# A change to a kernel

A Trainium2 kernel in raw Bass. Each change is traced through the code before it is run; then its result is given, and at the end why.

## The inputs

From the reference program:

~~~python
kernel_name = 'mk_adj_ffn_d1_adj_r2_20ecc3'
~~~

The reference program's inputs, by name, type and shape:

~~~text
x: float32 [128, 128, 128]
adj: float32 [128, 128, 128]
L0_gnn_e_weight: float32 [128, 128]
L0_gnn_Wx: float32 [128, 128]
L0_gnn_Wh: float32 [128, 128]
L0_gnn_b: float32 [128]
L0_ffn_gate_w: float32 [128, 16]
L0_ffn_gate_b: float32 [16]
L0_ffn_w1: float32 [16, 128, 256]
L0_ffn_b1: float32 [16, 256]
L0_ffn_w2: float32 [16, 256, 128]
L0_ffn_b2: float32 [16, 128]
L0_ffn_gamma: float32 [128]
L0_ffn_beta: float32 [128]
~~~

## The kernel

This version passes the check below. Parts that the changes do not touch are left out, as marked.

~~~python
from contextlib import ExitStack
import concourse.bass as bass
from concourse import mybir
F32 = mybir.dt.float32
BF16 = mybir.dt.bfloat16
I32 = mybir.dt.int32
U32 = mybir.dt.uint32
ALU = mybir.AluOpType
ACT = mybir.ActivationFunctionType
AX_X = mybir.AxisListType.X
P = 128
QUAD = 4
NQ = P // QUAD
SLOTS = 8
UN = 4
PAIR = 2 * QUAD
NPAIR = NQ // 2
GNN_EPS = 1e-7
LN_EPS = 1e-5
C_MEAN, C_RSTD, C_W1, C_W2, C_TOKEN, C_POS1, C_POS2, C_SPARE = range(P, P + 8)
W_A = P + 8
C_Z, C_Y = P + 8, P + 8 + P
W_B = C_Y + P
NOWHERE = 1 << 20
ROOT_1 = (3 / 8) ** 0.2
ROOT_0 = (3 / 8 * ROOT_1) ** 0.2
ROOT_BITS = 1594523507.0
def build(nc, x, adj, eW, Wx, Wh, b, gate_w, gate_b, w1, b1, w2, b2, gamma, beta, out):
    NE, _, F = w1.shape
    NBLK = P + NE
    NQUAD = NBLK // QUAD
    RING = 12
    NIT = NBLK + 8
    NIN = NBLK + 4
    PAIRS = NE // 2
    REGION = P * P + 2 * P
    TAIL = PAIRS * REGION
    SHIFT = 4096
    ROWS = TAIL + NE * P
    with ExitStack() as ctx:
        def sb(name, shape, dt=F32):
            return ctx.enter_context(nc.sbuf_tensor(name, shape, dt))
        front = ExitStack()
        def fsb(name, shape, dt=F32):
            return front.enter_context(nc.sbuf_tensor(name, shape, dt))
        def sem(name):
            return ctx.enter_context(nc.semaphore(name))
        bank = [ctx.enter_context(nc.psum_tensor(f"bank{i}", [P, 512], F32)) for i in range(8)]
        ps_agg = bank[0:2]
        ps_rnn = bank[2:4]
        ps_ht, ps_xt, ps_lg = bank[4], bank[5], bank[6]
        ident = sb("ident", [P, P])
        mhalf = sb("mhalf", [P, 2 * QUAD])
# ... lines 54 to 94 left out
        Wh_sb = fsb("Wh_sb", [P, P])
        bcol = fsb("bcol", [P, 1])
        gw_sb = fsb("gw_sb", [P, NE])
        gb_bc = fsb("gb_bc", [P, NE])
        eWcT = fsb("eWcT", [P, P])
        Ec = fsb("Ec", [P, P])
        gwc = fsb("gwc", [P, NE])
        xq = fsb("xq", [P, SLOTS, QUAD * P])
        aq = fsb("aq", [P, SLOTS, QUAD * P])
        xs = fsb("xs", [P, 2, QUAD * P])
        AX = fsb("AX", [P, P, P])
        HT = fsb("HT", [P, 2, QUAD * P])
        x2r = fsb("x2r", [P, UN, QUAD * P])
        st = fsb("st", [P, SLOTS, QUAD, W_A])
        dd = fsb("dd", [P, 2, PAIR])
        ex = fsb("ex", [P, 2, PAIR])
        den = fsb("den", [P, 2, PAIR])
        unit = fsb("unit", [P, 1])
        hot = fsb("hot", [P, 2, (QUAD + 1) * 2 * NE], BF16)
        picked = fsb("picked", [P, QUAD * 2, NE])
        x1T = fsb("x1T", [P, 2, QUAD * P])
        bnb = fsb("bnb", [P, SLOTS, QUAD, 6])
        mv = fsb("mv", [P, SLOTS, QUAD, 2])
        nrm = fsb("nrm", [P, SLOTS, QUAD])
        sc = fsb("sc", [P, 5, 2 * QUAD])
        scq = fsb("scq", [P, SLOTS, QUAD])
        bnb2 = fsb("bnb2", [P, 2, QUAD, 6])
        ve2 = fsb("ve2", [P, 2, PAIR])
        root_y = fsb("root_y", [P, 2, PAIR])
        root_a = fsb("root_a", [P, 2, PAIR])
        root_b = fsb("root_b", [P, 2, PAIR])
        lgs = fsb("lgs", [P, 2, PAIR, NE])
        mx8 = fsb("mx8", [P, 2, PAIR, 8])
        ix8 = fsb("ix8", [P, 2, PAIR, 8], U32)
        s_ld = [sem(f"s_ld{i}") for i in range(SLOTS)]
        s_x2 = [sem(f"s_x2{i}") for i in range(UN)]
        s_w = sem("s_w")
        s_const = sem("s_const")
        s_scq = sem("s_scq")
        s_prep = sem("s_prep")
        s_prepe = sem("s_prepe")
        s_bn = sem("s_bn")
        s_st = sem("s_st")
        s_pc = sem("s_pc")
        s_xs = sem("s_xs")
        s_m1 = sem("s_m1")
        s_ae = sem("s_ae")
        s_rn = sem("s_rn")
        s_th = sem("s_th")
        s_ht = sem("s_ht")
        s_x1 = sem("s_x1")
        s_b2 = sem("s_b2")
        s_v2 = sem("s_v2")
        s_pr = sem("s_pr")
        s_r2 = sem("s_r2")
        s_root = sem("s_root")
        s_keep = sem("s_keep")
        s_xt = sem("s_xt")
        s_xe = sem("s_xe")
        s_lg = sem("s_lg")
        s_l1 = sem("s_l1")
        s_l2 = sem("s_l2")
        s_mx = sem("s_mx")
        s_ix = sem("s_ix")
        s_kt = sem("s_kt")
        s_fill = sem("s_fill")
        s_fv = sem("s_fv")
        s_sct = [sem(f"s_sct{i}") for i in range(SLOTS)]
        s_dd, s_ex, s_w1, s_hot, s_tok, s_cnt, s_pos, s_sel, s_red, s_d, s_den, s_chain = (
            sem("s_" + k) for k in ("dd", "ex", "w1", "hot", "tok", "cnt", "pos", "sel", "red", "d", "den", "chain"))
        padded, starts, tables = sem("padded"), sem("starts"), sem("tables")
        padded_b, coded, s_row = sem("padded_b"), sem("coded"), sem("s_row")
        r_w, r_c, r_pool, r_b2, w2_ok = (sem(k) for k in ("r_w", "r_c", "r_pool", "r_b2", "w2_ok"))
        dram_a = nc.dram_tensor("rows_by_first", [ROWS, W_A], F32)
        dram_b = nc.dram_tensor("rows_by_second", [ROWS, W_B], F32)
        x_bt = x.rearrange("b l d -> l b d")
        a_bt = adj.rearrange("b l m -> l b m")
        block = front.enter_context(nc.Block())
        def hold(eng, semaphore, value):
            value = value if isinstance(value, int) else eng.to_reg(value)
            eng.wait_ge(s_const, 1)
            eng.wait_ge(semaphore, value)
        regs = {}
        def numbers(eng, table, most=NE - 1):
            n = regs[id(eng)] = regs.get(id(eng), 0) + 1
            four = [eng.alloc_register(f"expert{n}_{j}") for j in range(QUAD)]
            eng.reg_load(four, table)
            return [bass.RuntimeValue.of_register_unchecked(k).with_bounds(min_val=0, max_val=most) for k in four]
        def pad(eng, e0):
            for e in (e0, e0 + 4):
                for row in numbers(eng, padi[0:1, e:e + 4], ROWS - P):
                    eng.dma_start(dram_a.ap()[bass.ds(row, P), :], filler[:, 0:W_A]).then_inc(padded, 16)
        def pad_b(eng):
            for e in range(0, NE, 4):
                for row in numbers(eng, padi[0:1, NE + e:NE + e + 4], ROWS - P):
                    eng.dma_start(dram_b.ap()[bass.ds(row, P), :], filler[:, :]).then_inc(padded_b, 16)
        limit = {}
        def scatter(dst, idx, src, n):
            return nc.gpsimd.indirect_dma_start(dst, bass.IndirectOffsetOnAxis(ap=idx, axis=0), src, None,
                                                bounds_check=limit[n], oob_is_err=False)
        def beyond(q, n):
            return not (isinstance(q, int) and q < n)
        def quads(eng, body, n=UN):
            for u in range(n):
                body(u, u)
            with eng.Fori(1, NQ // n) as J:
                for u in range(n):
                    body(n * J + u, u)
        @block.sync
        def _(sp):
            for dst, src in ((eW_sb[:, :], eW), (Wx_sb[:, :], Wx), (Wh_sb[:, :], Wh),
                             (gw_sb[:, :], gate_w), (bcol[:, :], b.rearrange("(u o) -> u o", o=1)),
                             (gb_bc[:, :], gate_b.rearrange("(o e) -> o e", o=1).broadcast_to([P, NE]))):
                sp.dma_start(dst, src).then_inc(s_w, 16)
            def batches(q, u):
                if beyond(q, SLOTS):
                    sp.wait_ge(s_m1, q - SLOTS + 1)
                sp.dma_start(xq[:, u, :].rearrange("p (b d) -> p b d", b=QUAD),
                             x_bt[:, bass.ds(QUAD * q, QUAD), :]).then_inc(s_ld[u], 16)
                sp.dma_start(aq[:, u, :].rearrange("p (b d) -> p b d", b=QUAD),
                             a_bt[:, bass.ds(QUAD * q, QUAD), :]).then_inc(s_ld[u], 16)
            def tiles(q, u):
                if beyond(q, UN):
                    sp.wait_ge(s_x1, q - UN + 1)
                sp.dma_start(x2r[:, u, :].rearrange("p (i d) -> p i d", i=QUAD),
                             x[:, bass.ds(QUAD * q, QUAD), :]).then_inc(s_x2[u], 16)
            def filled(dst, w, n):
                return sp.dma_start(dst.rearrange("(i p) w -> p i w", p=P),
                                    filler[:, 0:w].rearrange("p (o w) -> p o w", o=1).broadcast_to([P, n, w]))
            quads(sp, batches, SLOTS)
            for u in range(UN):
                tiles(u, u)
# ... lines 227 to 235 left out
            for c in range(2):
                sp.dma_start(W1b[:, :, F + c], b1.rearrange("e (c f) -> c f e", c=2)[c],
                             allow_slow_non_contiguous=True).then_inc(r_w, 16)
            for dst, src in ((gm_bc, gamma), (bt_bc, beta)):
                sp.dma_start(dst[:, :], src.rearrange("(o e) -> o e", o=1).broadcast_to([P, P])).then_inc(r_w, 16)
            with sp.Fori(2, NQ // UN) as J:
                for u in range(UN):
                    tiles(UN * J + u, u)
# ... lines 244 to 246 left out
        def _(pool):
# ... lines 248 to 255 left out
            pool.wait_ge(s_pc, 2)
            g.tensor_scalar(center[:, :], ident[:, :], -1.0 / P, None, ALU.add).then_inc(s_const, 1)
            g.memset(filler[:, :], 0.0).then_inc(s_pc, 1)
            pool.wait_ge(s_pc, 3)
# ... lines 260 to 263 left out
            def scale(q, u):
# ... lines 265 to 268 left out
                g.tensor_tensor(sc[:, 1, :], mv[:, u - 1:u + 1, :, 1].rearrange("p u j -> p (u j)"), eps_ln[:, :], ALU.add)
                g.tensor_scalar(sc[:, 0, :], nrm[:, u - 1:u + 1, :].rearrange("p u j -> p (u j)"), GNN_EPS, None,
                                ALU.max).then_inc(s_pc, 1)
                pool.wait_ge(s_pc, n + 1)
                g.tensor_tensor(sc[:, 2, :], sc[:, 0, :], sc[:, 1, :], ALU.mult).then_inc(s_pc, 1)
                pool.wait_ge(s_pc, n + 2)
                g.tensor_tensor(sc[:, 3, :], sc[:, 0, :], sc[:, 2, :], ALU.mult).then_inc(s_pc, 1)
                pool.wait_ge(s_pc, n + 3)
                if beyond(q, SLOTS):
                    pool.wait_ge(s_xs, q - SLOTS + 1)
                g.tensor_tensor(scq[:, u - 1:u + 1, :].rearrange("p u j -> p (u j)"), sc[:, 3, :], mhalf[:, :],
                                ALU.pow).then_inc(s_scq, 2)
            def send(q, u):
                hold(pool, s_tok, q + 1)
                pool.wait_ge(s_w1, q // 2 + 1)
                hold(pool, s_d, q + 1)
                for j in range(QUAD):
                    scatter(dram_a.ap(), st[:, u, j, C_POS1:C_POS1 + 1].bitcast(I32), st[:, u, j, :],
                            ROWS).then_inc(s_sct[u], 16)
            quads(pool, scale, SLOTS)
            pool.wait_ge(s_row, 1)
            for n in (P * P, ROWS):
# ... lines 291 to 297 left out
            g.iota(iota_e[:, :], [[0, 2 * QUAD], [1, NE]], base=0, channel_multiplier=0,
                   allow_small_or_imprecise_dtypes=True)
            ends = posr[:, 1, QUAD, :].rearrange("p (r k o) -> p r k o", r=2, o=2)
            g.iota(ends[:, :, :, 0], [[0, 2], [REGION, PAIRS]], base=0, channel_multiplier=0,
                   allow_small_or_imprecise_dtypes=True)
            g.iota(ends[:, :, :, 1], [[0, 2], [-REGION, PAIRS]], base=1 - REGION, channel_multiplier=0,
                   allow_small_or_imprecise_dtypes=True).then_inc(r_pool, 1)
            g.iota(tok[:, :], [[1, P]], base=0, channel_multiplier=P).then_inc(r_pool, 1)
            pool.wait_ge(r_pool, 5)
            g.tensor_copy(base[:, :], posr[:, 1, QUAD, :]).then_inc(r_c, 1)
            def rest():
                g.iota(iota_b[:, :], [[P, 2]], base=0, channel_multiplier=1,
                       allow_small_or_imprecise_dtypes=True)
                g.memset(et_pe[:, :, :], 0)
                g.memset(et_act[:, :, :], 0)
                g.memset(sel[:, :, :], 0.0).then_inc(r_pool, 1)
                pool.wait_ge(r_pool, 6)
                for k in range(3):
                    g.affine_select(out=sel[:, :, :], in_=sel[:, :, :], compare_op=ALU.not_equal, fill=1.0,
                                    base=-NE * k, pattern=[[-1, NE], [0, P]],
                                    channel_multiplier=1).then_inc(r_pool, 1)
                    pool.wait_ge(r_pool, 7 + k)
            rest()
            for q in range(NQ):
                send(q, q % SLOTS)
        @block.tensor
        def _(pe):
            mm = nc.tensor.matmul
            pe.wait_ge(s_w, 16 * 6)
            pe.wait_ge(s_const, 1)
            mm(bank[7][:, 0:P], eW_sb[:, :], center[:, :], start=True, stop=True).then_inc(s_prep, 1)
            pe.wait_ge(s_prepe, 1)
            mm(bank[7][:, P:2 * P], eWcT[:, :], Wx_sb[:, :], start=True, stop=True)
            mm(bank[7][:, 2 * P:2 * P + NE], center[:, :], gw_sb[:, :], start=True, stop=True).then_inc(s_prep, 1)
            pe.wait_ge(s_prepe, 2)
            def agg(q, u):
                pe.wait_ge(s_xs, q + 1)
                if beyond(q, 2):
                    pe.wait_ge(s_ae, q - 1)
                for j in range(QUAD):
                    i = mm(ps_agg[u % 2][:, j * P:(j + 1) * P], xs[:, u % 2, j * P:(j + 1) * P],
                           aq[:, u, j * P:(j + 1) * P], start=True, stop=True)
                i.then_inc(s_m1, 1)
            def turn_h(q, u):
                if beyond(q, 1):
                    pe.wait_ge(s_x1, q)
                for j in range(QUAD):
                    i = nc.tensor.transpose(ps_ht[:, j * P:(j + 1) * P], HT[:, u % 2, j * P:(j + 1) * P], ident[:, :])
                i.then_inc(s_ht, 1)
            def turn_x(q, u):
                pe.wait_ge(s_x1, q + 1)
                if beyond(q, 1):
                    pe.wait_ge(s_xe, q)
                for j in range(QUAD):
                    i = nc.tensor.transpose(ps_xt[:, j * P:(j + 1) * P], st[:, u % SLOTS, j, 0:P],
                                            ident[:, :])
                i.then_inc(s_xt, 1)
            def logits(q, u):
                pe.wait_ge(s_xe, q + 1)
                if beyond(q, 2):
                    pe.wait_ge(s_l1, q // 2)
                for j in range(QUAD):
                    c = (u % 2 * QUAD + j) * NE
                    i = mm(ps_lg[:, c:c + NE], x1T[:, u % 2, j * P:(j + 1) * P], gwc[:, :],
                           start=True, stop=True)
                i.then_inc(s_lg, 1)
            def count(q, u):
                pe.wait_ge(s_hot, q + 1)
                if beyond(q, 2):
                    pe.wait_ge(s_pos, q - 1)
                o, w = ps_agg[u % 2], 2 * NE
                m = hot[:, u % 2, w:]
                mm(o[:, 0:5 * w], ones[:, :], hot[:, u % 2, :], start=True, stop=False, skip_group_check=True)
                mm(o[:, 0:4 * w], tri[:, :], m, start=False, stop=False, skip_group_check=True)
                for k in range(3, 0, -1):
                    i = mm(o[:, (5 - k) * w:5 * w], ones[:, :], m[:, 0:k * w], start=False, stop=k == 1,
                           skip_group_check=True)
                i.then_inc(s_cnt, 1)
            def fresh(q, u):
                return mm(ps_rnn[u % 2][:, :], Ec[:, :], AX[:, bass.ds(QUAD * q, QUAD), :], start=True, stop=True,
                          skip_group_check=True)
            def steps(q, u):
                for k in range(QUAD):
                    if k or beyond(q, 1):
                        pe.wait_ge(s_th, QUAD * q + k)
                        h = (u if k else u - 1) % 2
                        mm(ps_rnn[u % 2][:, k * P:(k + 1) * P], Wh_sb[:, :],
                           HT[:, h, ((k - 1) % QUAD) * P:((k - 1) % QUAD + 1) * P], start=False, stop=True,
                           skip_group_check=True).then_inc(s_rn, 1)
                    if k == 0 and not (isinstance(q, int) and q == NQ - 1):
                        fresh(q + 1, u + 1)
                    if k == 1 and beyond(q, 1):
                        turn_h(q - 1, u - 1)
                    if k == 1 and beyond(q, 2):
                        logits(q - 2, u - 2)
                    if k == 2 and beyond(q, 4):
                        count(q - 4, u - 4)
                    if k == 3 and beyond(q, 1):
                        turn_x(q - 1, u - 1)
            quads(pe, agg, SLOTS)
            pe.wait_ge(s_ae, NQ)
            fresh(0, 0).then_inc(s_rn, 1)
            for q in range(NQ):
                steps(q, q % SLOTS)
            pe.wait_ge(s_th, P)
            turn_h(NQ - 1, UN - 1)
            logits(NQ - 2, UN - 2)
            count(NQ - 4, UN - 4)
            turn_x(NQ - 1, SLOTS - 1)
            logits(NQ - 1, UN - 1)
            for n in range(3, 0, -1):
                count(NQ - n, UN - n)
            pe.wait_ge(coded, 1)
            for r in range(2):
                for c in range(2):
                    k = 2 * r + c
                    i = mm(bank[7][0:1, k * P:(k + 1) * P], code[:, r, c:c + 1], ident[:, :], start=True, stop=True)
            i.then_inc(coded, 1)
        @block.scalar
        def _(act):
            a = nc.scalar.activation
            act.wait_ge(s_prep, 1)
            nc.scalar.copy(eWcT[:, :], bank[7][:, 0:P]).then_inc(s_prepe, 1)
            act.wait_ge(s_prep, 2)
            nc.scalar.copy(Ec[:, :], bank[7][:, P:2 * P])
            nc.scalar.copy(gwc[:, :], bank[7][:, 2 * P:2 * P + NE]).then_inc(s_prepe, 1)
            def scaled(q, u):
                act.wait_ge(s_scq, q + 1)
                act.wait_ge(s_ld[u], 32 * (q - u) // SLOTS + 32)
                if beyond(q, 2):
                    act.wait_ge(s_m1, q - 1)
                for j in range(QUAD):
                    i = a(xs[:, u % 2, j * P:(j + 1) * P], xq[:, u, j * P:(j + 1) * P], ACT.Identity,
                          scale=scq[:, u, j:j + 1])
                i.then_inc(s_xs, 1)
            def agg_out(q, u):
                act.wait_ge(s_m1, q + 1)
                nc.scalar.copy(AX[:, :, bass.ds(QUAD * q, QUAD)],
                               ps_agg[u % 2][:, :].rearrange("p (b t) -> p t b", b=QUAD)).then_inc(s_ae, 1)
            def first(q, u):
                scaled(q, u)
                if beyond(q, 1):
                    agg_out(q - 1, u - 1)
            def x1T_out(q, u):
                act.wait_ge(s_xt, q + 1)
                if beyond(q, 2):
                    act.wait_ge(s_lg, q - 1)
                nc.scalar.copy(x1T[:, u % 2, :], ps_xt[:, :]).then_inc(s_xe, 1)
            def exps(p):
                act.wait_ge(s_dd, p + 1)
                if p > 1:
                    act.wait_ge(s_w1, p - 1)
                a(ex[:, p % 2, :], dd[:, p % 2, :], ACT.Exp).then_inc(s_ex, 1)
            def sums(p):
                act.wait_ge(s_ex, p + 1)
                a(den[:, p % 2, :], ex[:, p % 2, :], ACT.Identity, bias=unit[:, :]).then_inc(s_den, 1)
            def tokens(q, u):
                if not beyond(q, 1):
                    act.wait_ge(r_pool, 5)
                if beyond(q, SLOTS):
                    act.wait_ge(s_sct[u % SLOTS], 64 * (q - u % SLOTS) // SLOTS)
                nc.scalar.copy(st[:, u % SLOTS, :, C_TOKEN].bitcast(I32),
                               tok[:, bass.ds(QUAD * q, QUAD)]).then_inc(s_tok, 1)
            def steps(q, u):
                for k in range(QUAD):
                    if k == 0 and beyond(q, 2):
                        act.wait_ge(s_ht, q - 1)
                    act.wait_ge(s_rn, QUAD * q + k + 1)
                    a(HT[:, u % 2, k * P:(k + 1) * P], ps_rnn[u % 2][:, k * P:(k + 1) * P], ACT.Tanh,
                      bias=bcol[:, :]).then_inc(s_th, 1)
                    if k == 0 and beyond(q, 2):
                        x1T_out(q - 2, u - 2)
                    if k == 1 and q % 2 == 0 and q > 3:
                        exps(q // 2 - 2)
                        sums(q // 2 - 2)
                    if k == 0:
                        tokens(q, u)
                    if k == 2:
                        w2_mean(q)
                    if k == 3:
                        w2_centre(q)
            w2v = W2[:, :, :, :].rearrange("p e c f -> p (e c) f")
            def w2_mean(q):
                if isinstance(q, int) and q == 0:
                    act.wait_ge(r_b2, 16 * 4)
                else:
                    hold(act, w2_ok, 2 * q)
                a(w2junk[:, :], w2v[:, bass.ds(q, 1), :].rearrange("p o f -> p (o f)"), ACT.Identity, scale=-1.0 / P,
                  accum_out=w2m[:, bass.ds(q, 1)]).then_inc(w2_ok, 1)
            def w2_centre(q):
                hold(act, w2_ok, 2 * q + 1)
                w = w2v[:, bass.ds(q, 1), :].rearrange("p o f -> p (o f)")
                a(w, w, ACT.Identity, bias=w2m[:, bass.ds(q, 1)]).then_inc(w2_ok, 1)
            quads(act, first, SLOTS)
            agg_out(NQ - 1, UN - 1)
            for q in range(NQ):
                steps(q, q % SLOTS)
            x1T_out(NQ - 2, UN - 2)
            x1T_out(NQ - 1, UN - 1)
            for p in range(NPAIR - 2, NPAIR):
                exps(p)
                sums(p)
            act.wait_ge(starts, 1)
            pad(act, 8)
        @block.vector
        def _(dve):
            v = nc.vector
            def stats(q, u):
                dve.wait_ge(s_ld[u], 32 * (q - u) // SLOTS + 32)
                if beyond(q, SLOTS):
                    dve.wait_ge(s_scq, q - u % 2 - SLOTS + 2)
                for j in range(QUAD):
                    i = v.bn_stats(bnb[:, u, j, :], xq[:, u, j * P:(j + 1) * P])
                i.then_inc(s_bn, 1)
                dve.wait_ge(s_bn, q + 1)
                v.tensor_reduce(nrm[:, u, :], aq[:, u, :].rearrange("p (b d) -> p b d", b=QUAD), AX_X, ALU.add)
                for j in range(QUAD):
                    i = v.bn_aggr(mv[:, u, j, :], bnb[:, u, j, :])
                i.then_inc(s_st, 1)
            def tile_a(q, u):
                dve.wait_ge(s_ht, q + 1)
                dve.wait_ge(s_x2[u % UN], 16 * (q - u % UN) // UN + 16)
                if beyond(q, SLOTS):
                    dve.wait_ge(s_sct[u], 64 * (q - u) // SLOTS)
                v.tensor_tensor(st[:, u, :, 0:P], ps_ht[:, :].rearrange("p (i d) -> p i d", i=QUAD),
                                x2r[:, u % UN, :].rearrange("p (i d) -> p i d", i=QUAD), ALU.add).then_inc(s_x1, 1)
            def tile_b(q, u):
                dve.wait_ge(s_x1, q + 1)
                for j in range(QUAD):
                    i = v.bn_stats(bnb2[:, u % 2, j, :], st[:, u, j, 0:P])
                i.then_inc(s_b2, 1)
            def tile_b2(q, u):
                hold(dve, s_b2, q + 1)
                for j in range(QUAD):
                    i = v.bn_aggr(st[:, u, j, C_MEAN:C_RSTD + 1], bnb2[:, u % 2, j, :])
                i.then_inc(s_pr, 1)
            def two(p, c):
                s = 2 * p % SLOTS
                return st[:, s:s + 2, :, c].rearrange("p u j -> p (u j)")
            def tile_b3(p):
                dve.wait_ge(s_pr, 2 * p + 2)
                if p > 1:
                    dve.wait_ge(s_r2, p - 1)
                v.tensor_scalar(ve2[:, p % 2, :], two(p, C_RSTD), LN_EPS, None, ALU.add).then_inc(s_v2, 1)
            def root_0(p):
                dve.wait_ge(s_v2, p + 1)
                v.tensor_scalar(root_y[:, p % 2, :].bitcast(I32), ve2[:, p % 2, :].bitcast(I32), -0.5, ROOT_BITS,
                                ALU.mult, ALU.add).then_inc(s_root, 1)
            def square(n):
                def part(p):
                    h = p % 2
                    dve.wait_ge(s_root, 8 * p + 4 * n + 1)
                    v.tensor_tensor(root_a[:, h, :], root_y[:, h, :], root_y[:, h, :], ALU.mult).then_inc(s_root, 1)
                return part
            def against(n):
                def part(p):
                    h = p % 2
                    dve.wait_ge(s_root, 8 * p + 4 * n + 2)
                    v.tensor_tensor(root_b[:, h, :], root_a[:, h, :], ve2[:, h, :], ALU.mult).then_inc(s_root, 1)
                return part
            def inner(n, scale):
                def part(p):
                    h = p % 2
                    dve.wait_ge(s_root, 8 * p + 4 * n + 3)
                    v.scalar_tensor_tensor(out=root_a[:, h, :], in0=root_b[:, h, :], scalar=-10 / 3 * scale ** 2,
                                           in1=root_b[:, h, :], op0=ALU.add, op1=ALU.mult).then_inc(s_root, 1)
                return part
            def outer(n, scale):
                def part(p):
                    h = p % 2
                    dve.wait_ge(s_root, 8 * p + 4 * n + 4)
                    y = root_y[:, h, :]
                    i = v.scalar_tensor_tensor(out=two(p, C_RSTD) if n else y, in0=root_a[:, h, :],
                                               scalar=5 * scale ** 4, in1=y, op0=ALU.add, op1=ALU.mult)
                    i.then_inc(s_r2 if n else s_root, 1)
                return part
            sq_0, ag_0, in_0, ou_0 = square(0), against(0), inner(0, ROOT_0), outer(0, ROOT_0)
            sq_1, ag_1, in_1, ou_1 = square(1), against(1), inner(1, ROOT_1), outer(1, ROOT_1)
            def gate_1(p):
                s = 2 * p % SLOTS
                dve.wait_ge(s_lg, 2 * p + 2)
                dve.wait_ge(s_r2, p + 1)
                v.tensor_tensor(lgs[:, p % 2, :, :], ps_lg[:, 0:PAIR * NE].rearrange("p (i e) -> p i e", i=PAIR),
                                st[:, s:s + 2, :, C_RSTD:C_RSTD + 1].rearrange("p u j o -> p (u j) o")
                                .broadcast_to([P, PAIR, NE]), ALU.mult).then_inc(s_l1, 1)
            def gate_2(p):
                h = p % 2
                dve.wait_ge(s_l1, p + 1)
                v.tensor_tensor(lgs[:, h, :, :], lgs[:, h, :, :],
                                gb_bc[:, :].rearrange("p (o e) -> p o e", o=1).broadcast_to([P, PAIR, NE]),
                                ALU.add).then_inc(s_l2, 1)
            def gate_3(p):
                h = p % 2
                if p > 1:
                    dve.wait_ge(s_hot, 2 * p - 2)
                dve.wait_ge(s_l2, p + 1)
                for j in range(PAIR):
                    i = v.max(mx8[:, h, j, :], lgs[:, h, j, :])
                i.then_inc(s_mx, 1)
            def apart(p):
                h = p % 2
                dve.wait_ge(s_mx, p + 1)
                if p > 1:
                    dve.wait_ge(s_ex, p - 1)
                v.tensor_tensor(dd[:, h, :], mx8[:, h, :, 1], mx8[:, h, :, 0], ALU.subtract).then_inc(s_dd, 1)
            def gate_4(q, u):
                h = q // 2 % 2
                dve.wait_ge(s_mx, q // 2 + 1)
                for j in range(q % 2 * QUAD, q % 2 * QUAD + QUAD):
                    i = v.max_index(ix8[:, h, j, :], mx8[:, h, j, :], lgs[:, h, j, :])
                i.then_inc(s_ix, 1)
            def gate_5(q, u):
                j = q % 2 * QUAD
                dve.wait_ge(s_ix, q + 1)
                if beyond(q, 2):
                    dve.wait_ge(s_cnt, q - 1)
                v.tensor_tensor(hot[:, u % 2, 2 * NE:].rearrange("p (j r e) -> p j r e", j=QUAD, r=2),
                                ix8[:, q // 2 % 2, j:j + QUAD, 0:2].rearrange("p j (r o) -> p j r o", o=1)
                                .broadcast_to([P, QUAD, 2, NE]),
                                iota_e[:, :].rearrange("p (j r e) -> p j r e", j=QUAD, r=2),
                                ALU.is_equal).then_inc(s_hot, 1)
            def soft_2(p):
                dve.wait_ge(s_den, p + 1)
                v.reciprocal(two(p, C_W1), den[:, p % 2, :]).then_inc(s_red, 1)
            def soft_3(p):
                dve.wait_ge(s_red, p + 1)
                v.tensor_tensor(two(p, C_W2), two(p, C_W1), ex[:, p % 2, :], ALU.mult).then_inc(s_w1, 1)
            def place_1(q, u):
                h = u % 2
                dve.wait_ge(s_cnt, q + 1)
                if beyond(q, 1):
                    dve.wait_ge(s_sel, q)
                v.tensor_tensor(posr[:, h, :, :],
                                ps_agg[h][:, 0:(QUAD + 1) * 2 * NE].rearrange("p (j k) -> p j k", j=QUAD + 1),
                                posr[:, 1 - h, QUAD:QUAD + 1, :].broadcast_to([P, QUAD + 1, 2 * NE]),
                                ALU.add).then_inc(s_pos, 1)
            def place_2(q, u):
                h = u % 2
                dve.wait_ge(s_pos, q + 1)
                if beyond(q, 1):
                    dve.wait_ge(s_d, q)
                v.tensor_tensor(picked[:, :, :], posr[:, h, 0:QUAD, :].rearrange("p j (r e) -> p (j r) e", r=2),
                                hot[:, h, 2 * NE:].rearrange("p (k e) -> p k e", e=NE), ALU.mult).then_inc(s_sel, 1)
            def place_3(q, u):
                dve.wait_ge(s_sel, q + 1)
                v.tensor_reduce(st[:, u, :, C_POS1:C_POS2 + 1].bitcast(I32),
                                picked[:, :, :].rearrange("p (j r) e -> p j r e", r=2), AX_X, ALU.max,
                                apply_absolute_value=True).then_inc(s_d, 1)
            n = [0]
            def link(i):
                n[0] += 1
                i.then_inc(s_chain, 1)
                dve.wait_ge(s_chain, n[0])
            quads(dve, stats, SLOTS)
            dve.wait_ge(s_w, 16 * 6)
            dve.wait_ge(r_b2, 16 * 4)
            B = 3 * NE
            link(v.memset(b2s[:, :], 0.0))
            link(v.tensor_reduce(b2m[0:B, :], b2k[0:B, :], AX_X, ALU.add))
            link(v.tensor_scalar(b2m[0:B, :], b2m[0:B, :], -1.0 / P, None, ALU.mult))
            link(v.tensor_scalar(b2k[0:B, :], b2k[0:B, :], b2m[0:B, :], None, ALU.add))
            link(v.tensor_copy(b2hi[0:B, :], b2k[0:B, :]))
            link(v.tensor_tensor(b2k[0:B, :], b2k[0:B, :], b2hi[0:B, :], ALU.subtract))
            link(v.tensor_copy(b2mid[0:B, :], b2k[0:B, :]))
            link(v.tensor_tensor(b2k[0:B, :], b2k[0:B, :], b2mid[0:B, :], ALU.subtract))
            link(v.tensor_copy(b2lo[0:B, :], b2k[0:B, :]))
            link(v.tensor_copy(b2s[0:B, :], b2lo[0:B, :]))
            link(v.tensor_copy(b2s[0:2 * NE, :], b2mid[0:2 * NE, :]))
            link(v.tensor_copy(b2s[0:NE, :], b2hi[0:NE, :]))
            dve.wait_ge(r_c, 1)
            link(v.memset(hot[:, :, 0:2 * NE], 0.0))
            def one(part, q):
                if 0 <= q < NQ:
                    part(q, q % SLOTS)
            def pair(part, p):
                if 0 <= p < NPAIR:
                    part(p)
            def odd(t):
                p = (t - 3) // 2
                one(tile_a, t - 1)
                one(tile_b, t - 1)
                pair(gate_1, p)
                one(tile_b2, t - 1)
                pair(gate_2, p)
                one(place_1, t - 4)
                pair(gate_3, p)
                one(place_2, t - 4)
                pair(apart, p)
# ... lines 686 to 688 left out
            def even(t):
# ... lines 690 to 709 left out
                pair(ou_1, p)
            for t in range(0, NQ + 4, 2):
                even(t)
                odd(t + 1)
            dve.wait_ge(s_d, NQ)
            final = posr[:, (NQ - 1) % 2, QUAD, :]
            pads = padi[:, :].rearrange("p (k o) -> p k o", o=2)
            ends = final[0:1, :].rearrange("p (k o) -> p k o", o=2)
            v.tensor_copy(pads[:, :, 0], ends[:, :, 0])
            v.tensor_scalar(pads[:, :, 1], ends[:, :, 1], -1.0, float(1 - P), ALU.mult, ALU.add).then_inc(starts, 1)
            link(v.memset(zeros[:, :], 0.0))
            link(v.memset(stride[:, :, :, :], float(SHIFT)))
            link(v.tensor_tensor(cnt[:, :], final, base[:, :], ALU.subtract))
            link(v.tensor_scalar(cnti[:, :], cnt[:, :], float(P - 1), None, ALU.add))
            link(v.tensor_scalar(nbi[:, :], cnti[:, :], 7, None, ALU.arith_shift_right))
            link(v.tensor_copy(nb[:, :, :].rearrange("p r e -> p (r e)"), nbi[:, :]))
            for r in range(2):
                link(v.tensor_tensor_scan(iend[:, r, :], nb[:, r, :], zeros[:, :], 0.0, ALU.add, ALU.add))
            halves = nb[:, :, :].rearrange("p r (k o) -> p r k o", o=2)
            link(v.tensor_tensor(stride[:, :, :, 0], halves[:, :, :, 0], halves[:, :, :, 1], ALU.add))
            link(v.tensor_scalar(stride[:, :, :, 0], stride[:, :, :, 0], -1.0, float(REGION // P + SHIFT), ALU.mult,
                                 ALU.add))
            every = [P, 2, 2, NE]
# ... lines 733 to 735 left out
            link(v.tensor_tensor(past[:, :, :, :], past[:, :, :, :],
                                 stride[:, :, :, :].rearrange("p r (c k) o -> p r c (k o)", c=1).broadcast_to(every), ALU.mult))
            link(v.tensor_reduce(code[:, :, :], past[:, :, :, :], AX_X, ALU.add))
            v.tensor_tensor(code[:, :, :], code[:, :, :],
# ... lines 740 to 742 left out
            link(v.tensor_copy(vi[:, :, :], bank[7][0:1, :].rearrange("p (r i) -> p r i", r=2)[:, :, 0:NIN]))
            link(v.tensor_scalar(ei[:, :, :], vi[:, :, :], SHIFT.bit_length() - 1, None, ALU.arith_shift_right))
            v.tensor_scalar(si[:, :, :], vi[:, :, :], SHIFT - 1, None, ALU.bitwise_and)
            v.tensor_scalar(et_act[:, :, 0:NIN], ei[:, :, :], NE - 1, None, ALU.min)
            link(v.tensor_scalar(et_pe[:, :, 2:NIN + 2], ei[:, :, :], NE - 1, None, ALU.min))
            v.tensor_scalar(sti[:, :, :], si[:, :, :], float(P), None, ALU.mult).then_inc(tables, 1)
        front.close()
        R = sb("R", [P, RING, QUAD, W_B])
# ... lines 751 to 768 left out
        def loads_of(r, G, u):
            return 64 * (G - u) // RING + 64
        with nc.Block() as block:
            def passes(eng, body):
                for r in range(2):
                    n = NQUAD // RING
                    for u in range(RING):
                        body(r, u, u + NQUAD * r, u, False)
                    with eng.Fori(1, n - 1) as J:
                        for u in range(RING):
                            body(r, RING * J + u, RING * J + u + NQUAD * r, u, False)
                    for u in range(RING):
                        q = NQUAD - RING + u
                        body(r, q, q + NQUAD * r, u, u == RING - 1)
            @block.sync
            def _(sp):
                def quad(r, q, G, u, last):
                    if not (isinstance(G, int) and G < RING):
                        sp.wait_ge(e_sc[u], 64 * (G - u) // RING)
                    rows = numbers(sp, sti[0:1, r, bass.ds(QUAD * q, QUAD)], ROWS - P)
                    for j, row in enumerate(rows):
                        if r == 0:
                            sp.dma_start(R[:, u, j, 0:W_A], dram_a.ap()[bass.ds(row, P), :]).then_inc(e_ld[u], 16)
                        else:
                            sp.dma_start(R[:, u, j, :], dram_b.ap()[bass.ds(row, P), :]).then_inc(e_ld[u], 16)
                sp.wait_ge(tables, 1)
                for u in range(SLOTS):
                    sp.wait_ge(s_sct[u], 64 * NQ // SLOTS)
                sp.wait_ge(s_fill, 32)
                sp.wait_ge(padded, 16 * NE)
                for r in range(2):
                    if r == 0:
                        for u in range(RING):
                            quad(r, u, u, u, False)
                        pad_b(sp)
                    else:
                        sp.wait_ge(padded_b, 16 * NE)
                        for u in range(RING):
                            sp.wait_ge(e_sc[u], 64 * NQUAD // RING)
                    with sp.Fori(1 - r, NQUAD // RING) as J:
                        for u in range(RING):
                            quad(r, RING * J + u, RING * J + u + NQUAD * r, u, False)
                for u in range(RING):
                    sp.wait_ge(e_sc[u], 64 * 2 * NQUAD // RING)
            @block.gpsimd
            def _(pool):
                g = nc.gpsimd
                def quad(r, q, G, u, last):
                    for j in range(QUAD):
                        if r == 0:
# ... lines 819 to 822 left out
                            scatter(dram_b.ap(), R[:, u, j, C_POS2:C_POS2 + 1].bitcast(I32), R[:, u, j, :],
                                    ROWS).then_inc(e_sc[u], 16)
                        else:
                            if j == 0:
                                hold(pool, e_fin, G - NQUAD + 1)
# ... lines 828 to 831 left out
            def _(pe):
                mm = nc.tensor.matmul
                pe.wait_ge(r_w, 16 * 5)
                pe.wait_ge(r_pool, 9)
                pe.wait_ge(w2_ok, 2 * NQ)
                pe.wait_ge(tables, 1)
                def turn(r, G, u):
                    if r:
                        pe.wait_ge(e_ld[u], loads_of(r, G, u))
                    else:
                        pe.wait_ge(e_z, G + 1)
                    if not (isinstance(G, int) and G < 1):
                        pe.wait_ge(e_xe, G)
                    for j in range(QUAD):
                        i = nc.tensor.transpose(ps_z[:, j * P:(j + 1) * P], R[:, u, j, C_Z:C_Y],
                                                ident[:, :])
                    i.then_inc(e_zt, 1)
                def first(G, u, h):
                    if h == 0:
                        pe.wait_ge(e_xe, G + 1)
                    pe.wait_ge(e_wc, 2 * G + h + 1)
                    for c in range(2):
                        for j in range(2 * h, 2 * h + 2):
                            i = mm(ps_h[c][h][:, (j % 2) * P:(j % 2 + 1) * P], wr[:, u % 2, j, c * P:(c + 1) * P],
                                   xT[:, u % 2, j * P:(j + 1) * P], start=True, stop=True)
                    i.then_inc(e_h, 1)
                def second(r, G, h, e):
# ... lines 859 to 864 left out
                    for k in range(2):
                        o = ps_o[h][:, k * P:(k + 1) * P]
                        mm(o, sel[:, bass.ds(e[k], 1), :].rearrange("p o m -> p (o m)"), b2s[:, :], start=True,
                           stop=False, skip_group_check=True)
                        for c in range(2):
                            i = mm(o, hs[:, h, c, k * P:(k + 1) * P],
                                   W2[:, bass.ds(e[k], 1), c, :].rearrange("p o f -> p (o f)"), start=False,
                                   stop=c == 1, skip_group_check=True)
                    i.then_inc(e_o, 1)
                def experts(r, q):
                    return numbers(pe, et_pe[0:1, r, bass.ds(QUAD * q, QUAD)])
                def quad(r, q, G, u, last):
                    start = isinstance(q, int) and q == 0
                    if start:
                        turn(r, G, u)
                    first(G, u, 0)
                    e = experts(r, q)
                    if not start:
                        second(r, G - 1, 1, e[0:2])
                    first(G, u, 1)
                    if not last:
                        turn(r, G + 1, (u + 1) % RING)
# ... lines 887 to 891 left out
            def _(act):
# ... lines 893 to 895 left out
                def turn_out(G, u):
                    act.wait_ge(e_zt, G + 1)
                    nc.scalar.copy(xT[:, u % 2, :], ps_z[:, :]).then_inc(e_xe, 1)
                def weights(r, q, G, u, j, e):
                    if j == 0 and not (isinstance(G, int) and G < 2):
                        act.wait_ge(e_h, 2 * G - 2)
                        if r == 0 or (isinstance(q, int) and q < 2):
                            act.wait_ge(e_r0, 2 * G - 2)
                        act.wait_ge(e_r1, 2 * G - 2)
                    i = nc.scalar.copy(wr[:, u % 2, j, :], W1b[:, bass.ds(e, 1), :].rearrange("p o f -> p (o f)"))
                    if j % 2:
                        i.then_inc(e_wc, 1)
                def relu(r, G, u, h):
                    n = 2 * G + h
                    act.wait_ge(e_h, n + 1)
                    if not (isinstance(G, int) and G < 1):
                        act.wait_ge(e_o, n - 1)
                    for c in range(2) if r else range(1, 2):
                        for k in range(2):
                            i = a(hs[:, h, c, k * P:(k + 1) * P], ps_h[c][h][:, k * P:(k + 1) * P], ACT.Relu,
                                  bias=wr[:, u % 2, 2 * h + k, F + c:F + c + 1])
                    i.then_inc(e_r1, 1)
                def root(G):
                    n = G - NQUAD
                    act.wait_ge(e_ve, n + 1)
                    if not (isinstance(n, int) and n < 1):
                        act.wait_ge(e_rs, n)
                    a(fsd[:, :], fve[:, :], ACT.Sqrt).then_inc(e_sd, 1)
                def experts(r, q):
                    return numbers(act, et_act[0:1, r, bass.ds(QUAD * q, QUAD)])
# ... lines 926 to 948 left out
            def _(dve):
                v = nc.vector
                dve.wait_ge(r_w, 16 * 5)
                def zed(r, G, u):
                    dve.wait_ge(e_ld[u], loads_of(r, G, u))
                    for j in range(QUAD):
                        i = v.tensor_scalar(R[:, u, j, C_Z:C_Y], R[:, u, j, 0:P],
                                            R[:, u, j, C_MEAN:C_MEAN + 1], R[:, u, j, C_RSTD:C_RSTD + 1],
                                            ALU.subtract, ALU.mult)
                    i.then_inc(e_z, 1)
                def relu(G, u, h):
                    n = 2 * G + h
                    dve.wait_ge(e_h, n + 1)
                    if not (isinstance(G, int) and G < 1):
                        dve.wait_ge(e_o, n - 1)
                    for k in range(2):
                        i = v.tensor_scalar(hs[:, h, 0, k * P:(k + 1) * P], ps_h[0][h][:, k * P:(k + 1) * P],
                                            wr[:, u % 2, 2 * h + k, F:F + 1], 0.0, ALU.add, ALU.max)
                    i.then_inc(e_r0, 1)
                def share(r, G, u, h):
                    dve.wait_ge(e_o, 2 * G + h + 1)
                    w = C_W2 if r else C_W1
                    for k in range(2):
                        j = 2 * h + k
                        y = R[:, u, j, C_Y:W_B]
                        i = v.scalar_tensor_tensor(out=y, in0=ps_o[h][:, k * P:(k + 1) * P],
                                                   scalar=R[:, u, j, w:w + 1],
                                                   in1=y if r else R[:, u, j, C_Z:C_Y], op0=ALU.mult,
                                                   op1=ALU.add)
                    i.then_inc(e_acc, 1)
                def norm_a(G, u):
# ... lines 980 to 989 left out
                    dve.wait_ge(e_ag, m + 1)
                    v.tensor_scalar(fve[:, :], fmv[:, :, 1], LN_EPS, None, ALU.add).then_inc(e_ve, 1)
                def norm_b(G, u):
                    m = G - NQUAD
                    y = R[:, u, :, C_Y:W_B]
                    v.tensor_tensor(y, y, gm_bc[:, :].rearrange("p (o d) -> p o d", o=1).broadcast_to([P, QUAD, P]),
                                    ALU.mult).then_inc(e_f1, 1)
                    dve.wait_ge(e_sd, m + 1)
                    v.reciprocal(frs[:, :], fsd[:, :]).then_inc(e_rs, 1)
# ... lines 999 to 1005 left out
                def add_beta(G, u):
                    dve.wait_ge(e_z, G + 1)
                    x1 = R[:, u, :, 0:P]
                    v.tensor_tensor(x1, x1, bt_bc[:, :].rearrange("p (o d) -> p o d", o=1).broadcast_to([P, QUAD, P]),
                                    ALU.add).then_inc(e_beta, 1)
# ... lines 1011 to 1035 left out
_INS = ['x', 'adj', 'L0_gnn_e_weight', 'L0_gnn_Wx', 'L0_gnn_Wh', 'L0_gnn_b', 'L0_ffn_gate_w', 'L0_ffn_gate_b',
        'L0_ffn_w1', 'L0_ffn_b1', 'L0_ffn_w2', 'L0_ffn_b2', 'L0_ffn_gamma', 'L0_ffn_beta']
def kernel(**inputs):
# ... lines 1039 to 1044 left out
    for name in _INS:
        a = _np.ascontiguousarray(inputs[name])
        arrays[f"in_{name}_dram"] = a
        args.append(nc.dram_tensor(f"in_{name}_dram", a.shape, _mybir.dt.from_np(a.dtype), kind="ExternalInput").ap())
    args.append(nc.dram_tensor("out_0_dram", inputs['x'].shape, F32, kind="ExternalOutput").ap())
# ... lines 1050 to 1053 left out
~~~

## The check

Each version is built for the chip and then run in the instruction-level simulator with its race detector on. The run must end, and the outputs must be finite and agree with the reference within bounds. A version can fail by a data race, a semaphore race, a deadlock, NaN or inf, wrong values, a read of memory that it has not written, or a refusal by the build. The simulator fills memory that was never written with NaN and refuses most reads of bytes that still belong to an earlier tile.

## Change 1, to the kernel above

~~~diff
--- before.py
+++ after.py
@@ -15,6 +15,7 @@
 UN = 4
 PAIR = 2 * QUAD
 NPAIR = NQ // 2
+LATE = 2
 GNN_EPS = 1e-7
 LN_EPS = 1e-5
 C_MEAN, C_RSTD, C_W1, C_W2, C_TOKEN, C_POS1, C_POS2, C_SPARE = range(P, P + 8)
@@ -137,6 +138,7 @@
         s_st = sem("s_st")
         s_pc = sem("s_pc")
         s_xs = sem("s_xs")
+        s_xl = sem("s_xl")
         s_m1 = sem("s_m1")
         s_ae = sem("s_ae")
         s_rn = sem("s_rn")
@@ -330,8 +332,11 @@
             mm(bank[7][:, P:2 * P], eWcT[:, :], Wx_sb[:, :], start=True, stop=True)
             mm(bank[7][:, 2 * P:2 * P + NE], center[:, :], gw_sb[:, :], start=True, stop=True).then_inc(s_prep, 1)
             pe.wait_ge(s_prepe, 2)
-            def agg(q, u):
-                pe.wait_ge(s_xs, q + 1)
+            def agg(q, u, late=False):
+                if late:
+                    pe.wait_ge(s_xl, q + LATE - NQ + 1)
+                else:
+                    pe.wait_ge(s_xs, q + 1)
                 if beyond(q, 2):
                     pe.wait_ge(s_ae, q - 1)
                 for j in range(QUAD):
@@ -394,9 +399,19 @@
                         count(q - 4, u - 4)
                     if k == 3 and beyond(q, 1):
                         turn_x(q - 1, u - 1)
-            quads(pe, agg, SLOTS)
+            for u in range(SLOTS):
+                agg(u, u)
+            with pe.Fori(1, NQ // SLOTS - 1) as J:
+                for u in range(SLOTS):
+                    agg(SLOTS * J + u, u)
+            for q in range(NQ - SLOTS, NQ):
+                agg(q, q % SLOTS, q >= NQ - LATE)
             pe.wait_ge(s_ae, NQ)
-            fresh(0, 0).then_inc(s_rn, 1)
+            for k in range(QUAD):
+                i = mm(ps_rnn[0][:, k * P:(k + 1) * P], Ec[:, :], AX[:, k:k + 1, :].rearrange("p o b -> p (o b)"),
+                       start=k == 0, stop=True, skip_group_check=True)
+                if k == 0:
+                    i.then_inc(s_rn, 1)
             for q in range(NQ):
                 steps(q, q % SLOTS)
             pe.wait_ge(s_th, P)
@@ -438,6 +453,17 @@
                 scaled(q, u)
                 if beyond(q, 1):
                     agg_out(q - 1, u - 1)
+            def rounds(n):
+                for u in range(n):
+                    first(u, u)
+                with act.Fori(1, NQ // n - 1) as J:
+                    for u in range(n):
+                        first(n * J + u, u)
+                for q in range(NQ - n, NQ):
+                    if q < NQ - LATE:
+                        first(q, q % n)
+                    else:
+                        agg_out(q - 1, q - 1)
             def x1T_out(q, u):
                 act.wait_ge(s_xt, q + 1)
                 if beyond(q, 2):
@@ -488,7 +514,7 @@
                 hold(act, w2_ok, 2 * q + 1)
                 w = w2v[:, bass.ds(q, 1), :].rearrange("p o f -> p (o f)")
                 a(w, w, ACT.Identity, bias=w2m[:, bass.ds(q, 1)]).then_inc(w2_ok, 1)
-            quads(act, first, SLOTS)
+            rounds(SLOTS)
             agg_out(NQ - 1, UN - 1)
             for q in range(NQ):
                 steps(q, q % SLOTS)
@@ -649,6 +675,13 @@
                 i.then_inc(s_chain, 1)
                 dve.wait_ge(s_chain, n[0])
             quads(dve, stats, SLOTS)
+            for q in range(NQ - LATE, NQ):
+                dve.wait_ge(s_scq, q + 1)
+                dve.wait_ge(s_m1, q - 1)
+                for j in range(QUAD):
+                    i = v.tensor_scalar(xs[:, q % 2, j * P:(j + 1) * P], xq[:, q % SLOTS, j * P:(j + 1) * P],
+                                        scq[:, q % SLOTS, j:j + 1], None, ALU.mult)
+                i.then_inc(s_xl, 1)
             dve.wait_ge(s_w, 16 * 6)
             dve.wait_ge(r_b2, 16 * 4)
             B = 3 * NE
~~~

### Trace

**Step 1. The hunks in diff order.**
- `LATE = 2` is a new constant.
- `s_xl` is a new semaphore.
- `agg` takes `late`, which chooses between waiting on `s_xl` and on `s_xs`.
- The PE loop `quads(pe, agg, SLOTS)` becomes 8 peeled trips, a `Fori(1, 3)`, and 8 static trips. `fresh(0, 0)` becomes four matmuls of 128 columns into `ps_rnn[0]` (bank 2), with `s_rn` incremented on the first.
- On ACT, `rounds` replaces `quads(act, first, SLOTS)`. Quads 30 and 31 keep only `agg_out`.
- On DVE, two quads of scaling are added. They read `xq`, `scq`, write `xs` and increment `s_xl`.

**Step 2. Do the PE trips still cover 0..31 with the right slots?**
NQ = 32 and SLOTS = 8. The peeled trips give q = 0..7. J = 1, 2 gives q = 8..23. The static tail gives 24..31 with u = `q % SLOTS` = 0..7. Late quads are 30 and 31, with u = 6 and 7, which are the `aq` slots those quads were loaded into. The `s_xl` wait is `q + LATE - NQ + 1`: 1 at q = 30 and 2 at q = 31. DVE increments `s_xl` once per quad, so the values fit. Coverage is unchanged.

**Step 3. ACT's trips.**
The peeled and looped parts cover 0..23, and 24..29 run `first(q, q % n)`. At q = 24, u = 0, so `agg_out(23, -1)` uses `ps_agg[-1 % 2]` = bank 1, the parity of 23. Trip 29 ends with `agg_out(28, 4)`. Trips 30 and 31 run `agg_out(29, 29)` and `agg_out(30, 30)`, with parities 1 and 0. The unchanged `agg_out(NQ - 1, UN - 1)` handles 31 with parity 1. So `s_ae` reaches 32, in order, and `s_xs` stops at 30.

**Step 4. Does any printed wait need `s_xs` above 30?**
In `scale`, `pool.wait_ge(s_xs, q - SLOTS + 1)` peaks at q = 31 with 24. PE's non-late agg peaks at q = 29 with 30. Parts of `scale` are left out, but the `s_xs` wait there is printed. No printed wait exceeds 30.

**Step 5. The new DVE writes to `xs`.**
For q = 30 the target is `xs[:, 0]`, whose previous user is quad 28. `dve.wait_ge(s_m1, 29)` is met when agg 28 has completed, and that agg had itself waited for ACT's write through `s_xs` 29. For q = 31 the target is `xs[:, 1]`. The wait on 30 covers agg 29. Overwrite and old write are both ordered by those `s_m1` waits.

The reader, agg 30, waits on `s_xl` 1. The increment sits on the last of four DVE instructions. The DVE queue is strict FIFO, the same shape as the increments on `i` in `stats`. The next `xs` write to the other slot leaves that data alone.

**Step 6. Are the DVE inputs ready and legal?**
`xq` slots 6 and 7: `stats(30, 6)` and `stats(31, 7)` waited on `s_ld[u]` up to 32·24/8 + 32 = 128 on this same engine, and no later load overwrites those slots because `batches` ends at quad 31. `scq`: the pair 30/31 is written by one Pool `pow` with an increment of 2, and waiting for 31 or 32 is met only at 32.

The instruction reads fp32 SBUF with a [P, 1] fp32 pointer scalar on the same starting partition. The Trainium skill's page on VectorE allows such an operand. The product x·scale equals what ACT's `Identity` with `scale=` computes. Bytes and values hold.

**Step 7. Could the added DVE waits close a cycle?**
DVE stops after all `stats`. Pool's last `scale` needs those `stats` and `s_xs` ≥ 24. ACT reaches `scaled(29)` from `s_scq` and `s_m1` alone. PE's agg 28 needs `s_xs` 29 and `s_ae` 27, and agg 29 needs `s_xs` 30 and `s_ae` 28, both supplied by ACT without DVE. Then DVE writes 30, agg 30 needs `s_ae` 29 from trip 29's `agg_out(28)`, and ACT's `agg_out(30)` follows. Agg 31 needs `s_ae` 30, from `agg_out(29)`. `pe.wait_ge(s_ae, NQ)` is met by `agg_out(31)`. The chain is acyclic.

**Step 8. Values of the split first projection.**
Each `AX[:, k:k+1, :]` is [P, 128], and the four together are the old `AX[:, 0:4, :]` in the same column order. The k = 0 matmul has `start=True`, which clears the written bits of the whole bank 2 on all quadrants and sets columns 0..127. Matmuls k = 1..3 have `start=False`. Their columns have clear bits, so they overwrite, as the Trainium skill's PSUM page states. Later, `steps(0)` at k = 1..3 adds `Wh` terms onto set bits. The arithmetic is right.

**Step 9. Who may touch bank 2 while k = 1..3 are still writing?**
The only increment is `if k == 0: i.then_inc(s_rn, 1)`, so `s_rn` = 1 when columns 0..127 land. PE then continues without any wait to write columns 128..511 of `ps_rnn[0]`. ACT is past `agg_out(31)`: PE waited for `s_ae` 32 before these matmuls. ACT's `steps(0)` has no `s_ht` wait at q = 0. It does `act.wait_ge(s_rn, QUAD * q + k + 1)`, here 1, and then runs `Tanh` from `ps_rnn[0][:, 0:128]`.

That is a ScalarE read of bank 2, partitions 0..127, against TensorE writes to the same bank and partitions. The columns are disjoint, so no byte overlaps. The PSUM page says, however, that a different address in the same bank and quadrant still collides, that hardware does not arbitrate, and that the guard must be per bank and quadrant.

**Step 10. Does anything else order that tanh after the three matmuls?**
ACT has only the `s_rn` ≥ 1 wait before the read. PE's next wait is in `steps(0)` at k = 1, `s_th` ≥ 1, which comes after the three matmuls on its queue and so orders nothing about them. In-order completion on PE makes k = 0 finish first, which is exactly what releases ACT early.

Before the change, a single matmul filled the bank and its completion carried `s_rn`. Elsewhere in `steps`, each PE write to the bank waits for the previous tanh, and `fresh(q + 1, u + 1)` goes to the other bank. The new overlap has no closing line.

**Step 11. Forecast.**
The DVE scaling, its counts and the trip lists close. The remaining fault is the early `s_rn` release: ACT's first tanh reads bank 2 while PE may be writing columns 128..511 of it, with no ordering on any schedule. ACT is idle at that point and can start at once, so the overlap is likely in time too. The forecast is a PSUM bank conflict reported as a data race. The residual doubt is whether disjoint columns are flagged.

Verdict before the run: it fails with a data race (chance of passing: 11 in 100).

### Result

The version failed with a data race.

~~~text
PsumBankConflict: PSUM bank conflict (core 0): Activation READ(bank2) and the earlier PE WRITE(bank2) both use PSUM bank 2, partitions 0-31, and nothing orders them: the earlier instruction is PE instruction #135 and engine Activation is only synchronized with PE instructions through #132.
Prior Instruction I-962 :  PE Matmult out=[dt.float32@bank2_set+384:[[512, 128], [1, 128]]] in=[dt.float32@AX_set+384:[[16384, 128], [1, 128]], dt.float32@Ec_set:[[128, 128], [1, 128]]] start_tensor_calc=False stop_tensor_calc=True tile_size=(128, 128) tile_position=(0, 0) 
Current Instruction I-2305 : ACT Activation wait:S[s_rn]>=1 out=[dt.float32@HT_set:[[1024, 128], [1, 128]]] in=[dt.float32@bank2_set:[[512, 128], [1, 128]], dt.float32@bcol_set:[[1, 128], [1, 1]], 1, 0] func=ActivationFunctionType.Tanh  update:S[s_th]++1
~~~

## Trying a fix

Step 9 found this fault. The prior write at `bank2_set+384` is the k = 3 matmul, PE #135; the tanh's `s_rn` >= 1 covers only k = 0, PE #132. The repair must put the increment on the fourth matmul, whose completion covers all four.

~~~diff
--- before.py
+++ after.py
@@ -411,6 +411,5 @@
                 i = mm(ps_rnn[0][:, k * P:(k + 1) * P], Ec[:, :], AX[:, k:k + 1, :].rearrange("p o b -> p (o b)"),
                        start=k == 0, stop=True, skip_group_check=True)
-                if k == 0:
-                    i.then_inc(s_rn, 1)
+            i.then_inc(s_rn, 1)
             for q in range(NQ):
                 steps(q, q % SLOTS)
~~~

Matmuls complete in order, so `s_rn` = 1 now follows every write of the split projection. The count stays one increment, and no PE wait stands before it, so no cycle appears. `steps(0)` still waits on `s_th` before each later write to bank 2. The split, the DVE scaling and `s_xl` remain. The small risk is a later fault that the first stop hid, perhaps through a left-out line. Chance of passing: 93 in 100.

The patched version passed the check.

The run confirms that the fourth matmul's increment orders the first tanh after all four writes; the patched version was not run on a chip. The cure gives up the early start. "must" is too strong: with the increment left on block 0, blocks 1 to 3 could instead be written behind a PE wait for `s_th` ≥ 1, which orders them after the first tanh. That form was not tested. "no PE wait stands before it" is false: `pe.wait_ge(s_ae, NQ)` precedes the loop, though no wait separates the matmuls. No run tested the DVE hunk alone.

## Why change 1 failed

The Trainium skill's PSUM page gives the rule that decides the case: two engines must be kept apart by bank and quadrant, not by address. Before the change one `fresh(0, 0)` filled the bank, and its completion carried `s_rn`, so no projection write was left when ACT read.

A chip is exposed too: the page says that such an overlap raises `PSUM_COLLISION` and mostly corrupts the read.

The trace in hindsight. The forecast was right. Steps 9 and 10 decided it and hold. One small slip stands in step 7: ACT does not reach `scaled(29)` from `s_scq` and `s_m1` "alone", because `scaled` also waits on `s_ld[u]`; that semaphore comes from the loads and closes no cycle. The result settles the doubt about "whether disjoint columns are flagged": they are. Step 4 covered printed waits only, since part of `scale` is left out; the patched version keeps the late DVE scaling and passes, so in the simulator that part raised no fault.

To carry over. When one matmul into a PSUM bank is split so that its reader can start early, check that every PE write to that bank and those quadrants, not just to the columns read, is ordered either before the read or after it.
